# A change to a kernel

A Trainium2 kernel in raw Bass. Each change is traced through the code before it is run; then its result is given, and at the end why.

## The inputs

From the reference program:

~~~python
kernel_name = 'mk_lm_tower_d1_tok_ids1024_r4_3bb9a3'
~~~

The reference program's inputs, by name, type and shape:

~~~text
x: int32 [8, 256]
L0_tok_emb: float32 [7500, 256]
L0_tok_attn_w: float32 [4, 4, 256, 256]
L0_tok_attn_b: float32 [4, 4, 256]
L0_tok_ln_a: float32 [4, 2, 256]
L0_tok_ln_b: float32 [4, 2, 256]
L0_tok_w1: float32 [4, 256, 1024]
L0_tok_b1: float32 [4, 1024]
L0_tok_w2: float32 [4, 1024, 256]
L0_tok_b2: float32 [4, 256]
L0_tok_norm_a: float32 [256]
L0_tok_norm_b: float32 [256]
L0_attn_gamma: float32 [256]
L0_attn_w_qkv: float32 [256, 3072]
L0_attn_w_out: float32 [1024, 256]
L0_attn_pm_k: float32 [16, 16, 64]
L0_attn_pm_v: float32 [16, 16, 64]
L0_ffn_gate_w: float32 [256, 16]
L0_ffn_gate_b: float32 [16]
L0_ffn_ew1: float32 [16, 256, 512]
L0_ffn_ew3: float32 [16, 256, 512]
L0_ffn_ew2: float32 [16, 512, 256]
L0_ffn_sw1: float32 [2, 256, 512]
L0_ffn_sw3: float32 [2, 256, 512]
L0_ffn_sw2: float32 [2, 512, 256]
~~~

## The kernel

This version passes the check below. Parts that the changes do not touch are left out, as marked.

~~~python
import concourse.bass as bass
from concourse import mybir
from contextlib import ExitStack
import numpy as np
F32 = mybir.dt.float32
I32 = mybir.dt.int32
U32 = mybir.dt.uint32
ALU = mybir.AluOpType
ACT = mybir.ActivationFunctionType
AX = mybir.AxisListType
P = 128
B, S, D = 8, 256, 256
NT = S // P
KD = D // P
PAIRS = B // 2
# ... lines 16 to 24 left out
E, TOPK, HID, SHARED = 16, 2, 512, 2
N = B * S
CAP = -(-(N * TOPK * 5) // (E * 4))
HT = HID // P
# ... lines 29 to 32 left out
class Tally:
# ... lines 34 to 38 left out
    def up(self, ins, by=1):
        ins.then_inc(self.sem, by)
        self.n += by
    def wait(self, eng, n=None, t=None):
# ... lines 43 to 46 left out
class SecondNorm:
# ... lines 48 to 57 left out
    def root(self, nc, pool, expo, s, second):
        a = s % 2
        pool.wait_ge(self.s_var, 2 * s + second + 1)
        if second:
            ins = nc.gpsimd.tensor_tensor(self.sd2[a][:], self.den[a][:], expo[:, 1, :], ALU.pow)
        else:
            ins = nc.gpsimd.tensor_tensor(self.sd[a][:], self.mv[a][:, :, 1], expo[:, 0, :], ALU.pow)
        ins.then_inc(self.s_sd, 1)
# ... lines 66 to 107 left out
def embed_and_encoder(nc, io, h, ident, weights, wqkv, wout, norm, normab, gamma, pmk, w_yT, w_qT0, w_kT0):
    JOBS = L * B
    GROUPS = 4
    ctx = ExitStack()
    with ctx:
        sb = lambda name, shape, dt=F32: ctx.enter_context(nc.sbuf_tensor(name, shape, dt))
        pb = lambda name, shape: ctx.enter_context(nc.psum_tensor(name, shape, F32))
        sem = lambda name: ctx.enter_context(nc.semaphore(name))
        cols = [sb(f"cols{i}", [P, COLS]) for i in range(2)]
        rows = [sb(f"rows{i}", [P, 3, D]) for i in range(2)]
# ... lines 118 to 157 left out
        for j in range(JOBS + 2):
            for c in range(GROUPS):
                for n in range(4):
                    use((j, "S", 4 * c + n), n)
                if c == 0:
                    use((j, "v"), 7), use((j - 1, "rT"), 0), use((j - 2, "down", 0), 7)
                if c == 1:
                    use((j - 1, "wo"), 7), use((j + 1, "yT"), 0), use((j - 2, "down", 1), 7)
# ... lines 166 to 169 left out
                jp, cp = divmod(GROUPS * j + c - 1, GROUPS)
                for n in range(4):
                    use((jp, "pt", 4 * cp + n), 4 + n % 2)
                if cp == 0:
                    use((jp, "o"), 6)
                for n, u in enumerate(SECOND.get((j, c), ())):
                    order.append((u, 2 + n % 2))
        place = {u: (b, sum(x == b for _, x in order[:n])) for n, (u, b) in enumerate(order)}
        s_const = sem("s_const")
        s_w2, s_w2c = sem("s_w2"), sem("s_w2c")
        s_rest = sem("s_rest")
        s_idx = sem("s_idx")
        s_gather = [sem(f"s_gather{s}") for s in range(B)]
        s_h = sem("s_h")
        s_w = [sem(f"s_w{i}") for i in range(2)]
        s_wf = [sem(f"s_wf{i}") for i in range(2)]
        s_full = [sem(f"s_full{i}") for i in range(8)]
        s_free = [sem(f"s_free{i}") for i in range(8)]
        s_max, s_rb, s_half, s_step = sem("max_ready"), sem("rb_ready"), sem("half_ready"), sem("dve_step")
        s_yn, s_var, s_sd = ([sem(f"{n}{k}_ready") for k in (1, 2)] for n in ("yn", "var", "sd"))
        NLOAD = 3
        def acquire(pe, u):
            b, n = place[u]
            pe.wait_ge(s_free[b], n + 1)
            return bank[b]
        def filled(ins, u):
            ins.then_inc(s_full[place[u][0]], 1)
        def take(eng, u):
            b, n = place[u]
            eng.wait_ge(s_full[b], n + 1)
            return bank[b]
        def release(ins, u):
            ins.then_inc(s_free[place[u][0]], 1)
        def evacuated(eng, u):
            b, n = place[u]
# ... lines 205 to 211 stand in the diff
            sp.dma_start(pe_sb[:], io["pe"]).then_inc(s_const, 16)
            sp.dma_start(ident[:], io["ident"]).then_inc(s_const, 16)
            sp.dma_start(cols[0][:], io["cols"][0]).then_inc(s_w[0], 16)
            sp.wait_ge(s_gather[0], 16 * NT)
            sp.dma_start(weights[0][:, 0:1024], io["wtok"][0, :, 0:1024]).then_inc(s_w[0], 16)
            sp.dma_start(qmask[:], io["qmask"]).then_inc(s_w[0], 16)
            sp.dma_start(weights[0][:, 1024:2048], io["wtok"][0, :, 1024:2048]).then_inc(s_rest, 16)
            sp.dma_start(rows[0][:], io["rows"][0].partition_broadcast(P)).then_inc(s_rest, 16)
            sp.wait_ge(s_gather[1], 16 * NT)
            sp.dma_start(weights[0][:, 2048:], io["wtok"][0, :, 2048:]).then_inc(s_wf[0], 16)
            for l in range(1, L):
                if l >= 2:
                    evacuated(sp, ((l - 1) * B - 1, "down", 1))
                sp.dma_start(weights[l % 2][:, 0:2048], io["wtok"][l, :, 0:2048]).then_inc(s_w[l % 2], 16)
                sp.dma_start(cols[l % 2][:], io["cols"][l]).then_inc(s_w[l % 2], 16)
                sp.dma_start(rows[l % 2][:], io["rows"][l].partition_broadcast(P)).then_inc(s_w[l % 2], 16)
                sp.dma_start(weights[l % 2][:, 2048:], io["wtok"][l, :, 2048:]).then_inc(s_wf[l % 2], 16)
            sp.dma_start(normab[:], io["normab"].partition_broadcast(P)).then_inc(s_w2c, 16)
            sp.dma_start(gamma[:], io["gamma"]).then_inc(s_w2c, 16)
            sp.dma_start(pmk[:], io["pmk"]).then_inc(s_w2c, 16)
            sp.dma_start(wqkv[:], io["wqkv"]).then_inc(s_w2, 16)
            sp.dma_start(wout[:], io["wout"]).then_inc(s_w2, 16)
        @block.gpsimd
        def _(pool):
            nc.gpsimd.memset(half[:], 0.5).then_inc(s_half, 1)
            nc.gpsimd.memset(expo[:, 0, :], 0.5).then_inc(s_half, 1)
            nc.gpsimd.memset(expo[:, 1, :], -0.5).then_inc(s_half, 1)
            pool.wait_ge(s_idx, 17)
            def gather(tiles):
                for j in tiles:
                    pool.indirect_dma_start(h[:, j // NT, j % NT, :], None, io["emb"],
                                            bass.IndirectOffsetOnAxis(ap=idxu[:, j:j + 1], axis=0)).then_inc(s_gather[j // NT], 16)
            gather(range(2 * NT))
            pool.wait_ge(s_half, 3)
# ... lines 246 to 271 left out
        @block.tensor
        def _(pe):
            pe.wait_ge(s_const, 32)
            def transposed(u, src, ready, n):
                g = acquire(pe, u)
                pe.wait_ge(ready, n)
                for k in range(KD):
                    for i in range(NT):
                        last = pe.transpose(g[:, k * S + i * P:k * S + i * P + P],
                                            src[:, i, k * P:(k + 1) * P], ident[:])
# ... lines 282 to 291 left out
            def feature_major(j, name, n):
                if not real(j):
                    return
                if name == "q":
                    evacuated(pe, (j, "yT"))
# ... lines 297 to 316 left out
            def project_out(j):
                if real(j):
                    evacuated(pe, (j, "o"))
                    token_major(j, "wo", oT, 3)
            def scores(j, c):
                if not real(j):
                    return
                if c == 0:
                    evacuated(pe, (j, "q"))
                    evacuated(pe, (j, "k"))
# ... lines 327 to 335 left out
            def turn_probs(j, c, n):
# ... lines 337 to 339 left out
                evacuated(pe, (j, "S", 4 * c + n))
                p = probs[(4 * c + n) % 8]
                for x in range(2):
                    for kb in range(NT):
                        last = pe.transpose(g[:, (NT * x + kb) * P:(NT * x + kb + 1) * P], p[:, x, kb * P:(kb + 1) * P], ident[:])
                filled(last, (j, "pt", 4 * c + n))
            def pv(j, c):
                if not real(j):
                    return
                if c == 0:
                    acquire(pe, (j, "o"))
                    evacuated(pe, (j, "v"))
                for n in (2, 3):
                    evacuated(pe, (j, "pt", 4 * c + n))
# ... lines 354 to 362 left out
            def ffn_up(j, i):
                if not real(j):
                    return
                if i == 0:
                    evacuated(pe, (j, "y2T"))
# ... lines 368 to 376 left out
            def ffn_down(j, i):
                if not real(j):
                    return
                if i == 0:
                    for n in (0, 2, 3):
                        evacuated(pe, (j, "up", n))
                g = acquire(pe, (j, "down", i))
# ... lines 384 to 386 left out
                filled(last, (j, "down", i))
            def second(u):
                _, n, i = u
                g = acquire(pe, u)
                if n == "yT":
                    pe.wait_ge(norm.s_yn, 1)
                    for k in range(KD):
                        for i in range(NT):
                            last = pe.transpose(g[:, k * S + i * P:k * S + i * P + P], norm.yn[:, i, k * P:(k + 1) * P], ident[:])
                    return filled(last, u)
                if n == "q" and i == 0:
                    pe.wait_ge(s_w2, 32)
                    evacuated(pe, ("w", "yT", 0))
# ... lines 400 to 408 left out
            for j in range(JOBS + 2):
                for c in range(GROUPS):
                    jp, cp = divmod(GROUPS * j + c - 1, GROUPS)
# ... lines 412 to 447 left out
        @block.scalar
        def _(act):
# ... lines 450 to 516 left out
            for j in range(JOBS + 2):
                for c in range(GROUPS):
                    jp, cp = divmod(GROUPS * j + c - 1, GROUPS)
# ... lines 520 to 541 left out
        @block.vector
        def _(dve):
# ... lines 544 to 602 left out
            def v_out(j):
# ... lines 604 to 609 left out
                bv = rows[buf(j)][:, R_BV, :].rearrange("p (n x d) -> p n x d", x=2, d=DK)
# ... lines 611 to 628 left out
            def recips(j):
                if not real(j):
                    return
                evacuated(dve, (j, "S", 15))
# ... lines 633 to 636 left out
            def o_norm(j):
                if not real(j):
                    return
                evacuated(dve, (j, "rT"))
# ... lines 641 to 643 left out
            def bias(j, row):
# ... lines 645 to 647 left out
                step.up(nc.vector.tensor_tensor(h[:, j % B], h[:, j % B],
                                                rows[buf(j)][:, row:row + 1, :].to_broadcast((P, NT, D)), ALU.add))
            def attended(j):
# ... lines 651 to 654 left out
                evacuated(dve, (j, "wo"))
                bias(j, R_BO)
            def fed_forward(j, i):
                if not real(j):
                    return
                u = (j, "down", i)
                g = take(dve, u)
                release(nc.vector.tensor_tensor(h[:, j % B, i, :], h[:, j % B, i, :], g[:, 0:D], ALU.add), u)
                evacuated(dve, u)
# ... lines 664 to 687 left out
            for j in range(JOBS + 2):
                for c in range(GROUPS):
                    jp, cp = divmod(GROUPS * j + c - 1, GROUPS)
# ... lines 691 to 734 left out
def attention_and_shared(nc, io, h, ident, weights, wqkv, wout, norm, normab, gamma, pmk, w_yT, w_qT0, w_kT0,
                         loads, XS, half_of):
    T16 = B * NT
    GR = 4 * B
    UP = SHARED * HT
    HALF = UP // 2
    SLOTS = 2 * UP + 4 * NT
# ... lines 742 to 747 left out
    ctx = ExitStack()
    with ctx:
        sb = lambda name, shape, dt=F32: ctx.enter_context(nc.sbuf_tensor(name, shape, dt))
        sem = lambda name: ctx.enter_context(nc.semaphore(name))
# ... lines 752 to 766 left out
        x_all = sb("x_all", [P, T16, ROW])
        xT = sb("xT_all", [P, KD, N])
        zeros = xT[:, 1, 0:4 * ROW].rearrange("p (r d) -> p r d", r=4)
        tokid = sb("tokid", [P, T16, 1])
        slot_u = [sb(f"slot_u{k}", [P, T16], U32) for k in range(TOPK)]
# ... lines 772 to 779 left out
        keys = sb("keys", [P, T16, E])
        pick = [sb(f"pick{k}", [P, T16, E]) for k in range(TOPK)]
# ... lines 782 to 790 left out
        same = sb("same", [P, P])
        before = sb("before", [P, P])
# ... lines 793 to 804 left out
        slotm = sb("slotm", [P, T16, E])
        work = sb("s_work", [P, T16, E])
        slotf = sb("slotf", [P, T16])
# ... lines 808 to 812 left out
        gT = [weights[0][:, 2048 * a:2048 * (a + 1)].rearrange("p (k s) -> p k s", k=UP) for a in range(2)]
        bank = [ctx.enter_context(nc.psum_tensor(f"w_bank{i}", [P, 512], F32)) for i in range(8)]
# ... lines 815 to 818 left out
        upper = lambda n: ("up", n // (2 * UP), n // UP % 2, n % UP)
# ... lines 820 to 870 left out
        for q in range(EARLY, PAIRS * SLOTS):
            t, n = divmod(q, SLOTS)
            if n < 2 * UP:
                use(("up", t) + divmod(n, UP), ring % 7)
                ring += 1
            elif (n - 2 * UP) % 4 == 0:
                use(("down", t, (n - 2 * UP) // 4), ring % 7)
                ring += 1
            if q == LAST_X:
                use(("xT", B - 1), ring % 7)
                ring += 1
            if q == LAST_LG:
                use(("lg", B - 1), ring % 7)
                ring += 1
            if q == KEYS_AT:
                use(("search",), 7)
        place = {u: (b, sum(x == b for _, x in order[:n])) for n, (u, b) in enumerate(order)}
        assert len(place) == len(order)
        s_full = [sem(f"w_full{i}") for i in range(8)]
        s_free = [sem(f"w_free{i}") for i in range(8)]
        s_const, s_gconst, s_sconst, s_shared, s_zero = (sem(n) for n in ("w_const", "g_const", "s_const", "m_shared", "m_zero"))
        s_max, s_probs, s_expo, s_step = (sem(n) for n in ("w_max", "w_probs_ready", "w_expo", "w_step"))
        s_var, s_rs, s_xn, s_lsub, s_lexp, s_keys = (sem(n) for n in ("g_var", "g_rs_ready", "g_xn", "g_lsub", "g_lexp", "s_keys"))
        s_keysT, s_cnt, s_tot, s_silu = (sem(n) for n in ("s_keysT", "s_cnt", "s_tot", "s_silu"))
        s_tail, s_off, s_slots = sem("s_tail"), sem("s_off"), sem("s_slots")
        def acquire(pe, u):
            b, n = place[u]
            pe.wait_ge(s_free[b], n + 1)
            return bank[b]
        def filled(ins, u):
            ins.then_inc(s_full[place[u][0]], 1)
        def take(eng, u):
            b, n = place[u]
            eng.wait_ge(s_full[b], n + 1)
            return bank[b]
        def release(ins, u):
            ins.then_inc(s_free[place[u][0]], 1)
# ... lines 908 to 914 stand in the diff
            sp.dma_start(pmv[:], io["pmv"]).then_inc(s_const, 16)
            sp.dma_start(gw[:], io["gate_w"]).then_inc(s_gconst, 16)
            sp.dma_start(gb[:], io["gate_b"].partition_broadcast(P)).then_inc(s_gconst, 16)
            sp.dma_start(iota[:], io["iota"].partition_broadcast(P)).then_inc(s_gconst, 16)
            sp.dma_start(tokid[:], io["tokid"]).then_inc(s_gconst, 16)
            sp.dma_start(half_of[:], io["half_of"]).then_inc(s_gconst, 16)
            sp.dma_start(weights[1][:], io["shared"].rearrange("p s n -> p (s n)")).then_inc(s_shared, 16)
            sp.wait_ge(s_zero, 2)
            for r in range(0, E * CAP, 4 * P):
                sp.dma_start(XS[r:r + 4 * P, :].rearrange("(p r) d -> p r d", r=4), zeros).then_inc(s_zero, 16)
            for dst, src in ((same, "same"), (before, "before"), (bits, "bits"), (base, "base")):
                sp.dma_start(dst[:], io[src]).then_inc(s_sconst, 16)
            evacuated(sp, ("v", B - 1, 3))
            for e in range(2):
                loads.up(sp, e)
                loads.down(sp, e)
            sp.wait_ge(loads.s_scat, 16 * TOPK * T16)
            for e in range(2):
                loads.places(sp, e)
        @block.gpsimd
        def _(pool):
            nc.gpsimd.memset(zeros, 0.0).then_inc(s_zero, 1)
            pool.wait_ge(s_zero, 1)
# ... lines 938 to 944 stand in the diff
            for s in range(B + 1):
                if seq(s + 2):
                    norm.root(nc, pool, expo, s + 2, 0)
                if seq(s - 1) and s < B:
                    gate_root(s - 1)
                if seq(s + 2):
# ... lines 951 to 959 stand in the diff
        def _(pe):
            def scores(G):
                s, w, half = G // 4, G % 4 // 2, G % 2
                a = s % 2
                gs = []
                for x in range(2):
                    for j in range(4):
                        if not x:
                            gs.append(acquire(pe, ("S", G, j)))
                        c = 2 * (2 * half + j // 2) + x
                        r = slice(64 * (j % 2), 64 * (j % 2) + 64)
                        last = pe.matmul(gs[j][:, x * KEYS2:(x + 1) * KEYS2], qT[a][r, c, w * P:(w + 1) * P],
                                         kT[a][r, c, w, :], start=True, stop=True)
                        if x:
                            filled(last, ("S", G, j))
            def turn_probs(G, part):
                u = ("pt", G, part)
                g = acquire(pe, u)
                p = probs[G % 2]
                if part == 0:
                    pe.wait_ge(s_probs, G + 1)
                if part < 2:
                    for n in range(4):
                        last = pe.transpose(g[:, n * P:(n + 1) * P], p[:, PM:, 4 * part + n], ident[:])
                else:
                    last = pe.transpose(g[:, 0:P], p[:, 0:PM, :].rearrange("p e n -> p (e n)"), ident[:])
                filled(last, u)
            def pv(G):
                w, half = G % 4 // 2, G % 2
                if G == 0:
                    pe.wait_ge(s_const, 32)
                if half == 0:
                    evacuated(pe, ("v", G // 4, 2 * w))
                    evacuated(pe, ("v", G // 4, 2 * w + 1))
                o = acquire(pe, ("o", G))
                for part in (1, 2):
                    evacuated(pe, ("pt", G, part))
# ... lines 997 to 1003 left out
            def y_T(s):
# ... lines 1005 to 1007 left out
                for k in range(KD):
                    for i in range(NT):
                        last = pe.transpose(g[:, k * S + i * P:k * S + i * P + P], norm.yn[:, i, k * P:(k + 1) * P], ident[:])
                filled(last, u)
            def project(n, s, i):
                u = (n, s, i)
                if n == "q" and i == 0:
                    evacuated(pe, ("yT", s))
# ... lines 1016 to 1022 left out
                else:
                    w, half = divmod(i, 2)
# ... lines 1025 to 1029 left out
            def project_out(s, i):
                u = ("wo", s, i)
                g = acquire(pe, u)
                for half in range(2):
                    evacuated(pe, ("o", 4 * s + 2 * i + half))
# ... lines 1035 to 1037 left out
            def x_T(s):
# ... lines 1039 to 1041 left out
                for k in range(KD):
                    for i in range(NT):
                        last = pe.transpose(g[:, k * S + i * P:k * S + i * P + P], x_all[:, s * NT + i, k * P:(k + 1) * P], ident[:])
                filled(last, u)
            def logits(s):
# ... lines 1047 to 1050 left out
                evacuated(pe, ("xT", s))
# ... lines 1052 to 1057 left out
            def up(u):
                _, t, a, i = u
                e, m = divmod(i, HT)
# ... lines 1061 to 1067 left out
            def down(t, a, i, part):
                u = ("down", t, a)
                if i == 0 and part == 0:
                    acquire(pe, u)
                    evacuated(pe, ("up", t, a, UP - 1))
                g = bank[place[u][0]]
                for k in range(HALF * part, HALF * (part + 1)):
                    e, m = divmod(k, HT)
                    last = pe.matmul(g[:, i * D:(i + 1) * D], gT[a][:, k, i * P:(i + 1) * P], w2[e][:, m, :],
                                     start=(k == 0), stop=(k == UP - 1))
# ... lines 1078 to 1106 left out
                    if 1 <= G <= GR:
                        turn_probs(G - 1, 2)
                    if c == 0 and seq(s - 2):
                        logits(s - 2)
                    if c == 0 and G >= 1:
                        pv(G - 1)
                    ahead(s, c, "C")
                    if c == 0 and seq(s):
                        project("v", s, 2)
                    if c == 1 and seq(s - 1):
                        project_out(s - 1, 1)
                    if c in (2, 3) and seq(s + 1):
                        project("k", s + 1, c)
                    if c > 0 and G <= GR:
                        pv(G - 1)
                    ahead(s, c, "D")
                    if c == 0 and seq(s):
                        project("v", s, 3)
                    if c == 0 and seq(s + 1):
                        y_T(s + 1)
                    if c == 1 and seq(s + 1):
                        project("k", s + 1, 0)
                    if c == 3 and seq(s - 1):
                        x_T(s - 1)
            def selection(q):
                if q == KEYS_AT:
                    acquire(pe, ("search",))
                    pe.wait_ge(s_keys, B)
                    kv = keys[:].rearrange("p (x t) e -> p x (t e)", x=2)
                    for x in range(2):
                        last = pe.transpose(sps[:, x * P:(x + 1) * P], kv[:, x, :], ident[:])
                    last.then_inc(s_keysT, 1)
                    pe.wait_ge(s_sconst, 64)
                if SEARCH_AT <= q < RANK_AT:
# ... lines 1141 to 1154 stand in the diff
                    last.then_inc(s_off, 1)
            sps = bank[7]
            for q in range(EARLY, PAIRS * SLOTS):
                t, n = divmod(q, SLOTS)
                if n < 2 * UP:
                    up(("up", t) + divmod(n, UP))
                else:
                    a, m = divmod(n - 2 * UP, 4)
                    down(t, a, *divmod(m, 2))
                if q == LAST_X:
                    x_T(B - 1)
                if q == LAST_LG:
                    logits(B - 1)
                selection(q)
        @block.scalar
        def _(act):
            def exps(G, j):
                if G >= GR:
                    return
                act.wait_ge(s_max, 4 * G + j + 1)
                g = bank[place["S", G, j][0]]
                for x in range(2):
                    col = 4 * (j // 2) + j % 2 + 2 * x
                    last = nc.scalar.activation(probs[G % 2][:, :, col], g[:, x * KEYS2:(x + 1) * KEYS2], ACT.Exp,
                                                bias=nmax[G % 2][:, col:col + 1], accum_out=rsum[G % 2][:, col:col + 1])
                release(last, ("S", G, j))
            def copy_pt(G, part):
                if not 0 <= G < GR:
                    return
                u = ("pt", G, part)
                g = take(act, u)
                n, to = (4, 4 * part) if part < 2 else (1, 8)
                release(nc.scalar.activation(pts[:, to:to + n, :], g[:, 0:n * P].rearrange("p (n s) -> p n s", n=n), ACT.Copy), u)
            def o_out(G):
# ... lines 1189 to 1200 left out
            def v_out(s, i):
                if seq(s):
                    u = ("v", s, i)
                    w, half = divmod(i, 2)
# ... lines 1205 to 1213 left out
            def x_out(s):
                if seq(s):
                    u = ("xT", s)
                    if s == 0:
                        act.wait_ge(s_zero, 2 + 16 * (E * CAP // (4 * P)))
# ... lines 1219 to 1232 left out
            def silus(u):
                _, t, a, i = u
                n = (2 * t + a) * UP + i
                g = take(act, u)
                if n >= 4:
                    evacuated(act, upper(n - 4))
# ... lines 1239 to 1242 left out
            def stored(t):
                for a in range(2):
                    s = 2 * t + a
                    evacuated(act, ("down", t, a))
                    act.dma_start(io["out"].rearrange("(s i p) d -> s p i d", p=P, i=NT)[s], h[:, s]).then_inc(loads.s_base, 16)
# ... lines 1248 to 1289 left out
            for q in range(EARLY, PAIRS * SLOTS):
                t, n = divmod(q, SLOTS)
                if n < 2 * UP:
                    silus(("up", t) + divmod(n, UP))
# ... lines 1294 to 1300 left out
            stored(PAIRS - 1)
        @block.vector
        def _(dve):
# ... lines 1304 to 1312 left out
            def do(ins):
                step.up(ins)
                step.wait(dve)
            def mask_max(G, j):
# ... lines 1317 to 1322 left out
                do(nc.vector.tensor_tensor(gv, gv, mask[:].to_broadcast((P, 2, KEYS2)), ALU.add))
# ... lines 1324 to 1331 left out
            def norm_probs(G):
# ... lines 1333 to 1335 left out
                evacuated(dve, ("S", G, 3))
                do(nc.vector.reciprocal(rinv[a][:], rsum[a][:]))
# ... lines 1338 to 1353 left out
            def gate_stats(s):
                if seq(s):
                    evacuated(dve, ("wo", s, 1))
                    do(nc.vector.memset(held, 0.0))
                    for i in range(NT):
                        last = nc.vector.bn_stats(g_stats[:, i, :], h[:, s, i, :])
                    do(last)
                    do(nc.vector.memset(held, 0.0))
                    for i in range(NT):
                        last = nc.vector.bn_aggr(g_mv[:, i, :], g_stats[:, i, :])
                    do(last)
# ... lines 1365 to 1373 left out
            def choose(s, part):
# ... lines 1375 to 1377 left out
                if part == 0:
                    evacuated(dve, ("lg", s))
                    do(nc.vector.tensor_reduce(lmax[:], logit[:, j, :], AX.X, ALU.max))
                    nc.vector.tensor_tensor(lsub[:], logit[:, j, :], spread(lmax), ALU.subtract).then_inc(s_lsub, 1)
                if part == 1:
# ... lines 1383 to 1386 left out
                    do(nc.vector.tensor_reduce(lsum[:], lexp[:], AX.X, ALU.add))
                    do(nc.vector.reciprocal(lmax[:], lsum[:]))
                    do(nc.vector.tensor_tensor(lwork[:], lexp[:], spread(lmax), ALU.mult))
                    do(nc.vector.tensor_tensor(score[:], lwork[:], gb[:].to_broadcast((P, NT, E)), ALU.add))
                    for i in range(NT):
                        last = nc.vector.max(top[:, i, :], score[:, i, :])
                    do(last)
                    for i in range(NT):
                        last = nc.vector.max_index(topi[:, i, :], top[:, i, :], score[:, i, :])
                    do(last)
                    do(nc.vector.tensor_copy(topf[:], topi[:]))
                    for k in range(TOPK):
                        do(nc.vector.tensor_tensor(pick[k][:, j, :], iota[:].to_broadcast((P, NT, E)),
                                                   topf[:, :, k:k + 1].to_broadcast((P, NT, E)), ALU.is_equal))
                    do(nc.vector.tensor_tensor(score[:], pick[0][:, j, :], pick[1][:, j, :], ALU.add))
                    do(nc.vector.tensor_tensor(lwork[:], score[:], logit[:, j, :], ALU.mult))
                    do(nc.vector.tensor_scalar(score[:], score[:], 1.0, -NEG, ALU.subtract, ALU.mult))
                    nc.vector.tensor_tensor(keys[:, j, :], lwork[:], score[:], ALU.add).then_inc(s_keys, 1)
            def up_out(u):
                _, t, a, i = u
                n = (2 * t + a) * UP + i
# ... lines 1408 to 1454 left out
                        choose(B - 2, 1)
                    ahead(s, c, "D")
            def count():
                nc.vector.tensor_scalar(junk, keysT, trial[:].bitcast(F32), None, ALU.is_ge, ALU.add, accum_out=cnt[:]).then_inc(s_cnt, 1)
            sps = bank[7]
            def search(q):
                if q == KEYS_AT:
                    dve.wait_ge(s_keysT, 1)
                    do(nc.vector.tensor_copy(keysT, sps[:, 0:2 * P].rearrange("p (x s) -> p x s", x=2)))
                    dve.wait_ge(s_sconst, 64)
                    do(nc.vector.tensor_tensor(trial[:], found[:], bits[:, 0:1], ALU.bitwise_xor))
                    count()
                if SEARCH_AT <= q < RANK_AT:
                    at = q - SEARCH_AT
                    dve.wait_ge(s_tot, at + 1)
                    do(nc.vector.tensor_scalar(passed[:], sps[:, 0:1], float(CAP) - 0.5, -1.0, ALU.is_gt, ALU.mult))
                    do(nc.vector.scalar_tensor_tensor(out=found[:], in0=bits[:, at:at + 1], scalar=passed[:],
                                                      in1=found[:], op0=ALU.bitwise_and, op1=ALU.bitwise_xor))
                    if at + 1 < STEPS:
                        do(nc.vector.tensor_tensor(trial[:], found[:], bits[:, at + 1:at + 2], ALU.bitwise_xor))
                        count()
            def ranked(src):
                for x in range(2):
                    last = nc.vector.tensor_tensor_scan(run[:, x, :], ones[:], src[:, x, :], 0.0, ALU.mult, ALU.add)
                do(last)
                nc.vector.tensor_copy(tot[:], run[:, :, P - 1]).then_inc(s_tail, 1)
            def offsets(n):
                dve.wait_ge(s_off, n)
                do(nc.vector.tensor_copy(off[:, 0:2], sps[:, 0:2]))
                do(nc.vector.tensor_tensor(off[:, 1:2], off[:, 1:2], sps[:, 2:3], ALU.add))
            def rank(q):
                n = q - RANK_AT
                if n == 0:
# ... lines 1488 to 1498 stand in the diff
                    do(last)
                    do(nc.vector.tensor_tensor(eq, eq, run, ALU.mult))
# ... lines 1501 to 1523 stand in the diff
                release(nc.vector.scalar_tensor_tensor(out=h[:, 2 * t + a], in0=g[:].rearrange("p (i d) -> p i d", i=NT),
                                                       scalar=1.0 / SHARED, in1=h[:, 2 * t + a], op0=ALU.mult, op1=ALU.add), u)
            gate_stats(B - 1)
            for q in range(EARLY, PAIRS * SLOTS):
                t, n = divmod(q, SLOTS)
                search(q)
                rank(q)
                if n < 2 * UP:
                    up_out(("up", t) + divmod(n, UP))
                elif n % 4 == 3:
                    down_out(t, (n - 2 * UP) // 4)
                if q == EARLY:
                    gate_norm(B - 1)
                if q == LAST_LG:
                    choose(B - 1, 0)
                    choose(B - 1, 1)
class ExpertLoads:
    def __init__(self, io, XS, we, sb, sem):
        self.io, self.XS, self.we = io, XS, we
        self.rows = [sb(f"xrows{a}", [P, -(-CAP // P), ROW]) for a in range(2)]
        self.s_up = [sem(f"e_up{a}") for a in range(2)]
        self.s_down = [sem(f"e_down{a}") for a in range(2)]
        self.s_rows = [sem(f"e_rows{a}") for a in range(2)]
        self.s_scat, self.s_base = sem("e_scat"), sem("e_base")
    def up(self, sp, e):
        sp.dma_start(self.we[e % 2][:, 0:4 * HID], self.io["experts"][e, :, 0:4 * HID]).then_inc(self.s_up[e % 2], 16)
    def down(self, sp, e):
        sp.dma_start(self.we[e % 2][:, 4 * HID:], self.io["experts"][e, :, 4 * HID:]).then_inc(self.s_down[e % 2], 16)
    def places(self, sp, e):
        full = CAP // P
        a, src = e % 2, self.XS[e * CAP:(e + 1) * CAP, :]
        sp.dma_start(self.rows[a][:, 0:full, :], src[0:full * P, :].rearrange("(i p) d -> p i d", p=P)).then_inc(self.s_rows[a], 16)
        sp.dma_start(self.rows[a][0:CAP - full * P, full, :], src[full * P:, :]).then_inc(self.s_rows[a], 16)
        sp.dma_start(self.rows[a][64:64 + CAP - full * P, full, D:], src[full * P:, D:]).then_inc(self.s_rows[a], 16)
def experts(nc, io, ident, loads, half_of):
    ctx = ExitStack()
# ... lines 1560 to 1566 stand in the diff
        sem = lambda name: ctx.enter_context(nc.semaphore(name))
        we, rows, s_rows = loads.we, loads.rows, loads.s_rows
        w1 = [w[:, 0:KD * HID].rearrange("p (k n) -> p k n", k=KD) for w in we]
        w3 = [w[:, KD * HID:2 * KD * HID].rearrange("p (k n) -> p k n", k=KD) for w in we]
        w2 = [w[:, 2 * KD * HID:].rearrange("p (k n) -> p k n", k=HT) for w in we]
        xeT = [sb(f"xeT{a}", [P, KD, CAP]) for a in range(2)]
        silu = [sb(f"e_silu{i}", [P, CAP]) for i in range(4)]
        gT = [sb(f"e_gT{a}", [P, HT, CAP]) for a in range(2)]
        tokf = sb("e_tokf", [P, RT])
        tok = [sb(f"e_tok{a}", [P, RT], U32) for a in range(3)]
        wcol = [sb(f"e_wcol{a}", [P, RT]) for a in range(3)]
        sums = sb("e_sums", [P, FULL, D])
        rest = sb("e_rest", [P, D // 2])
        scratch = sb("e_scratch", [P, 6])
        bank = [ctx.enter_context(nc.psum_tensor(f"e_bank{i}", [P, 512], F32)) for i in range(8)]
        order = [(0, "xT", k) for k in range(KD)]
        for e in range(E):
            order += [(e, "up", i) for i in range(HT)]
            if e + 1 < E:
                order += [(e + 1, "xT", k) for k in range(KD)]
            order += [(e, "up", i) for i in range(HT, 2 * HT)]
        place = {u: (n % 6, n // 6) for n, u in enumerate(order)}
        s_full = [sem(f"e_full{i}") for i in range(6)]
        s_free = [sem(f"e_free{i}") for i in range(6)]
        s_step, s_tok, s_new, s_done = sem("e_step"), sem("e_tok_ready"), sem("e_new"), sem("e_done")
        s_down, s_rest = sem("e_down_full"), sem("e_rest_full")
        s_old = [sem(f"e_old{i}") for i in range(RT)]
        tokens = io["out"]
        halves = io["out"].rearrange("n (x d) -> (n x) d", x=2)
        def acquire(pe, u):
            b, n = place[u]
            pe.wait_ge(s_free[b], n + 1)
            return bank[b]
        def filled(ins, u):
            ins.then_inc(s_full[place[u][0]], 1)
        def take(eng, u):
            b, n = place[u]
            eng.wait_ge(s_full[b], n + 1)
            return bank[b]
        def release(ins, u):
            ins.then_inc(s_free[place[u][0]], 1)
# ... lines 1608 to 1614 stand in the diff
                if e < E:
                    for k in range(KD):
                        take(sp, (e - 2, "xT", k))
                    sp.wait_ge(s_tok, e - 1)
                    loads.places(sp, e)
            places(2)
            for e in range(E - 1):
                if e and e + 1 < E:
                    sp.wait_ge(s_rest, e)
                    loads.down(sp, e + 1)
                places(e + 3)
                if e + 2 < E:
                    take(sp, (e, "up", 2 * HT - 1))
                    loads.up(sp, e + 2)
        @block.gpsimd
        def _(pool):
            pool.wait_ge(loads.s_base, 16 * B)
            for e in range(E):
                at = lambda i: bass.IndirectOffsetOnAxis(ap=tok[e % 3][:, i:i + 1], axis=0)
                part = lambda i: sums[:, i, :] if i < FULL else rest[:]
                table = lambda i: tokens if i < FULL else halves
                last = lambda i: N - 1 if i < FULL else 2 * N - 1
                pool.wait_ge(s_tok, e + 1)
                if e:
                    pool.wait_ge(s_done, 16 * RT * e)
                for i in range(RT):
                    pool.indirect_dma_start(part(i), None, table(i), at(i),
                                            bounds_check=last(i), oob_is_err=False).then_inc(s_old[i], 16)
                for i in range(RT):
                    pool.wait_ge(s_new, RT * e + i + 1)
                    pool.indirect_dma_start(table(i), at(i), part(i), None,
                                            bounds_check=last(i), oob_is_err=False).then_inc(s_done, 16)
            pool.wait_ge(s_done, 16 * RT * E)
        @block.tensor
        def _(pe):
            def rows_T(e):
                a = e % 2
                pe.wait_ge(s_rows[a], 48 * (e // 2 + 1))
                for k in range(KD):
# ... lines 1654 to 1661 stand in the diff
                m, x = divmod(i, 2)
                if i == 0:
                    pe.wait_ge(loads.s_up[a], 16 * (e // 2 + 1))
                    for k in range(KD):
                        evacuated(pe, (e, "xT", k))
                g = acquire(pe, u)
                for k in range(KD):
                    last = pe.matmul(g[:, 0:CAP], (w1, w3)[x][a][:, k, m * P:(m + 1) * P], xeT[a][:, k, :],
                                     start=(k == 0), stop=(k == KD - 1))
                filled(last, u)
            def down(e):
                a = e % 2
                pe.wait_ge(loads.s_down[a], 16 * (e // 2 + 1))
                for i in range(HT):
                    evacuated(pe, (e, "up", 2 * i + 1))
                if e:
                    pe.wait_ge(s_new, RT * e)
                g = bank[6]
                for i in range(FULL):
                    for k in range(HT):
                        last = pe.matmul(g[:, i * D:(i + 1) * D], gT[a][:, k, i * P:(i + 1) * P],
                                         w2[a][:, k, :], start=(k == 0), stop=(k == HT - 1))
                last.then_inc(s_down, 1)
                g = bank[7]
                for k in range(HT):
                    for x in range(2):
                        last = pe.matmul(g[64 * x:64 * x + 64, 0:D // 2], gT[a][:, k, FULL * P:CAP],
                                         w2[a][:, k, x * (D // 2):(x + 1) * (D // 2)], start=(k == 0), stop=(k == HT - 1))
                last.then_inc(s_rest, 1)
            rows_T(0)
            for e in range(E):
                for i in range(HT):
                    up(e, i)
                if e:
                    down(e - 1)
# ... lines 1697 to 1700 left out
            down(E - 1)
        @block.scalar
        def _(act):
            def rows_out(e):
                u = (e, "xT", 0)
                g = take(act, u)
                release(nc.scalar.activation(xeT[e % 2][:, 0, :], g[:, 0:CAP], ACT.Copy), u)
            def silus(e, m):
                n, u = e * HT + m, (e, "up", 2 * m)
                g = take(act, u)
                if n >= 4:
                    evacuated(act, ((n - 4) // HT, "up", 2 * ((n - 4) % HT) + 1))
                release(nc.scalar.activation(silu[n % 4][:], g[:, 0:CAP], ACT.Silu), u)
# ... lines 1714 to 1719 left out
        @block.vector
        def _(dve):
# ... lines 1722 to 1726 left out
            def rows_out(e):
                a, u = e % 2, (e, "xT", 1)
                g = take(dve, u)
                release(nc.vector.tensor_copy(xeT[a][:, 1, :], g[:, 0:CAP]), u)
                if e:
                    dve.wait_ge(s_tok, e)
                nc.vector.tensor_copy(wcol[e % 3][:], rows[a][:, :, D + 1 + e])
                nc.vector.tensor_copy(tokf[:, 0:FULL], rows[a][:, 0:FULL, D])
                step.up(nc.vector.tensor_scalar(tokf[:, FULL:RT], rows[a][:, FULL:RT, D], 2.0, half_of[:, 0:1], ALU.mult, ALU.add))
                step.wait(dve)
                nc.vector.tensor_copy(tok[e % 3][:], tokf[:]).then_inc(s_tok, 1)
            def up_out(e, m):
                u = (e, "up", 2 * m + 1)
                evacuated(dve, (e, "up", 2 * m))
                g = take(dve, u)
                release(nc.vector.tensor_tensor(gT[e % 2][:, m, :], g[:, 0:CAP], silu[(e * HT + m) % 4][:], ALU.mult), u)
            def add(e):
                w = wcol[e % 3]
                dve.wait_ge(s_down, e + 1)
                for i in range(FULL):
# ... lines 1747 to 1750 left out
                dve.wait_ge(s_old[FULL], 16 * (e + 1))
                nc.vector.scalar_tensor_tensor(out=rest[:], in0=bank[7][:, 0:D // 2], scalar=w[:, FULL:RT],
# ... lines 1753 to 1763 left out
def build(nc, io):
    XS = nc.dram_tensor("expert_rows", [E * CAP, ROW], F32).ap()
    with ExitStack() as ctx:
        sb = lambda name, shape, dt=F32: ctx.enter_context(nc.sbuf_tensor(name, shape, dt))
        sem = lambda name: ctx.enter_context(nc.semaphore(name))
        h = sb("h", [P, B, NT, D])
        ident = sb("ident", [P, P])
# ... lines 1771 to 1781 left out
        loads = ExpertLoads(io, XS, [wqkv[:, a, :] for a in range(2)], sb, sem)
        embed_and_encoder(nc, io, h, ident, weights, wqkv, wout, norm, normab, gamma, pmk, w_yT, w_qT0, w_kT0)
        attention_and_shared(nc, io, h, ident, weights, wqkv, wout, norm, normab, gamma, pmk, w_yT, w_qT0, w_kT0,
                             loads, XS, half_of)
        experts(nc, io, ident, loads, half_of)
def layout(x):
# ... lines 1788 to 1799 left out
    t["rows"] = np.stack([ab[:, 2], ab[:, 3], g["L0_tok_b2"]], axis=1)
# ... lines 1801 to 1805 left out
    t["ident"] = np.eye(P, dtype=np.float32)
# ... lines 1807 to 1823 left out
    same = e[:, None] == e[None, :]
# ... lines 1825 to 1827 left out
    t["base"] = (e * CAP - 1 - E * CAP).astype(np.float32).reshape(P, 1)
# ... lines 1829 to 1832 left out
def declare(nc, arrays):
    io = {k: nc.dram_tensor(f"in_{k}", a.shape, mybir.dt.from_np(a.dtype), kind="ExternalInput").ap()
          for k, a in arrays.items()}
    io["out"] = nc.dram_tensor("out_0", OUT[0], F32, kind="ExternalOutput").ap()
# ... lines 1837 to 1845 left out
~~~

## The check

Each version is built for the chip and then run in the instruction-level simulator with its race detector on. The run must end, and the outputs must be finite and agree with the reference within bounds. A version can fail by a data race, a semaphore race, a deadlock, NaN or inf, wrong values, a read of memory that it has not written, or a refusal by the build. The simulator fills memory that was never written with NaN and refuses most reads of bytes that still belong to an earlier tile.

## Change 1, to the kernel above

~~~diff
--- before.py
+++ after.py
@@ -205,7 +205,7 @@
             eng.wait_ge(s_free[b], n + 2)
         real = lambda j: 0 <= j < JOBS
         buf = lambda j: (j // B) % 2
-        block = ctx.enter_context(nc.Block())
+        block = ctx.enter_context(nc.Block(no_gpsimd_drain=True))
         @block.sync
         def _(sp):
             sp.dma_start(idx[:], io["idx"]).then_inc(s_idx, 16)
@@ -908,7 +908,7 @@
         def evacuated(eng, u):
             b, n = place[u]
             eng.wait_ge(s_free[b], n + 2)
-        block = ctx.enter_context(nc.Block())
+        block = ctx.enter_context(nc.Block(no_gpsimd_drain=True))
         @block.sync
         def _(sp):
             sp.dma_start(mask[:], io["mask"]).then_inc(s_const, 16)
@@ -938,7 +938,10 @@
             nc.gpsimd.memset(zeros[:, :, D:D + 1], float(4 * N)).then_inc(s_zero, 1)
             nc.gpsimd.memset(expo[:, 0, :], 0.5).then_inc(s_expo, 1)
             nc.gpsimd.memset(expo[:, 1, :], -0.5).then_inc(s_expo, 1)
-            pool.wait_ge(s_expo, 2)
+            for a in range(2):
+                pool.wait_ge(s_expo, 2 + a)
+                nc.gpsimd.memset(loads.rows[a][64:P, CAP // P, 0:D], 0.0).then_inc(s_expo, 1)
+            pool.wait_ge(s_expo, 4)
             def gate_root(s):
                 pool.wait_ge(s_var, s + 1)
                 nc.gpsimd.tensor_tensor(g_rs[:], g_ve[:], expo[:, 1, :], ALU.pow).then_inc(s_rs, 1)
@@ -951,9 +954,13 @@
                     norm.root(nc, pool, expo, s + 2, 1)
             gate_root(B - 1)
             pool.wait_ge(s_zero, 2 + 16 * (E * CAP // (4 * P)))
-            pool.wait_ge(s_slots, 1)
-            for j in range(T16):
-                for k in range(TOPK):
+            begin = {8: ("down", PAIRS - 2, 1)}
+            begin.update({14 + 6 * i: ("up", PAIRS - 1) + divmod(4 + 5 * i, UP) for i in range(3)})
+            for k in range(TOPK):
+                pool.wait_ge(s_slots, k + 1)
+                for j in range(T16):
+                    if T16 * k + j in begin:
+                        evacuated(pool, begin[T16 * k + j])
                     pool.indirect_dma_start(XS, bass.IndirectOffsetOnAxis(ap=slot_u[k][:, j:j + 1], axis=0), x_all[:, j, :], None,
                                             bounds_check=E * CAP - 1, oob_is_err=False).then_inc(loads.s_scat, 16)
         @block.tensor
@@ -1141,14 +1148,14 @@
                     pe.wait_ge(s_cnt, q - SEARCH_AT + 1)
                     pe.matmul(sps[:, 0:1], same[:], cnt[:], start=True, stop=True).then_inc(s_tot, 1)
                 n = q - RANK_AT
-                if n == 2:
+                if n == 0:
                     pe.wait_ge(s_tail, 1)
                     pe.matmul(sps[:, 0:1], same[:], cnt[:], start=True, stop=True).then_inc(s_off, 1)
-                if n in (6, 10):
-                    pe.wait_ge(s_tail, 2 if n == 6 else 3)
+                if n in (2, 5):
+                    pe.wait_ge(s_tail, 2 if n == 2 else 3)
                     pe.matmul(sps[:, 0:2], before[:], tot[:], start=True, stop=True)
                     pe.matmul(sps[:, 2:3], same[:], tot[:, 0:1], start=True, stop=True).then_inc(s_off, 1)
-                if n == 13:
+                if n == 7:
                     pe.wait_ge(s_tail, 4)
                     for x in range(2):
                         last = pe.transpose(sps[:, x * P:(x + 1) * P], slots[:, x, :], ident[:])
@@ -1488,11 +1495,11 @@
                     nc.vector.tensor_scalar(gt, keysT, found[:].bitcast(F32), None, ALU.is_gt, ALU.add, accum_out=cnt[:]).then_inc(s_tail, 1)
                     do(nc.vector.tensor_scalar(eq, keysT, found[:].bitcast(F32), None, ALU.is_equal))
                     do(nc.vector.tensor_scalar(asg, keysT, NEG, None, ALU.is_gt))
-                if n == 3:
+                if n == 1:
                     dve.wait_ge(s_off, 1)
                     do(nc.vector.tensor_scalar(need[:], sps[:, 0:1], -1.0, float(CAP), ALU.mult, ALU.add))
                     ranked(eq)
-                if n == 7:
+                if n == 3:
                     offsets(2)
                     for x in range(2):
                         last = nc.vector.tensor_scalar(run[:, x, :], run[:, x, :], off[:, x:x + 1], need[:, 0:1], ALU.add, ALU.is_le)
@@ -1501,23 +1508,21 @@
                     do(nc.vector.tensor_tensor(keep, gt, eq, ALU.add))
                     do(nc.vector.tensor_tensor(keep, keep, asg, ALU.mult))
                     ranked(keep)
-                if n == 11:
+                if n == 6:
                     offsets(3)
                     for x in range(2):
                         last = nc.vector.tensor_scalar(run[:, x, :], run[:, x, :], off[:, x:x + 1], base[:, 0:1], ALU.add, ALU.add)
                     do(last)
                     do(nc.vector.tensor_tensor(run, run, keep, ALU.mult))
                     nc.vector.tensor_scalar(slots, run, float(E * CAP), None, ALU.add).then_inc(s_tail, 1)
-                if n == 14:
+                if n == 8:
                     dve.wait_ge(s_off, 4)
                     do(nc.vector.tensor_copy(slotm[:], sps[:, 0:2 * P].rearrange("p (t e) -> p t e", e=E)))
                     for k in range(TOPK):
                         do(nc.vector.tensor_tensor(work[:], slotm[:], pick[k][:], ALU.mult))
                         do(nc.vector.tensor_reduce(slotf[:], work[:], AX.X, ALU.add))
-                        ins = nc.vector.tensor_copy(slot_u[k][:], slotf[:])
-                        if k < TOPK - 1:
-                            do(ins)
-                    ins.then_inc(s_slots, 1)
+                        nc.vector.tensor_copy(slot_u[k][:], slotf[:]).then_inc(s_slots, 1)
+                        dve.wait_ge(s_slots, k + 1)
             def down_out(t, a):
                 u = ("down", t, a)
                 g = take(dve, u)
@@ -1560,7 +1565,6 @@
     RT = -(-CAP // P)
     FULL = CAP // P
     REST = CAP - FULL * P
-    ROWS = [P] * FULL + [REST]
     assert REST == 64
     with ctx:
         sb = lambda name, shape, dt=F32: ctx.enter_context(nc.sbuf_tensor(name, shape, dt))
@@ -1608,7 +1612,7 @@
         def evacuated(eng, u):
             b, n = place[u]
             eng.wait_ge(s_free[b], n + 2)
-        block = ctx.enter_context(nc.Block())
+        block = ctx.enter_context(nc.Block(no_gpsimd_drain=True))
         @block.sync
         def _(sp):
             def places(e):
@@ -1654,8 +1658,7 @@
                     u = (e, "xT", k)
                     g = acquire(pe, u)
                     for i in range(RT):
-                        last = pe.transpose(g[:, i * P:i * P + ROWS[i]], rows[a][0:ROWS[i], i, k * P:(k + 1) * P],
-                                            ident[0:ROWS[i], 0:ROWS[i]])
+                        last = pe.transpose(g[:, i * P:(i + 1) * P], rows[a][:, i, k * P:(k + 1) * P], ident[:])
                     filled(last, u)
             def up(e, i):
                 a, u = e % 2, (e, "up", i)
~~~

### Trace

**1. Hunks in order.**
- Three `nc.Block()` calls gain `no_gpsimd_drain=True`.
- Pool, attention block: two memsets into `loads.rows[a][64:P, 2, 0:256]`, counted on `s_expo`, whose wait goes from 2 to 4.
- Pool scatter loop: `k` becomes the outer loop, `s_slots` is waited at `k + 1`, and four `evacuated(pool, ...)` waits on `s_free` are added.
- PE selection: steps move from n = 2, 6, 10, 13 to 0, 2, 5, 7, on bank 7 (`sps`).
- DVE rank: steps move from 3, 7, 11, 14 to 1, 3, 6, 8. `s_slots` now rises once per `k`, with a DVE wait after each.
- Experts: `ROWS` is removed. The `rows_T` transposes now take all 128 partitions of each row tile.

Constants: CAP = 20480/64 = 320, FULL = 2, RT = 3, REST = 64, UP = 8, SLOTS = 24, T16 = 16, PAIRS·SLOTS = 96.

**2. Block flag.** What can GpSimd leave unfinished at a block's end once its drain is gone?
- Experts: the last line is `pool.wait_ge(s_done, 16 * RT * E)`, and every old-row load precedes a store that is counted there through `s_new`.
- Attention: the scatters are counted on `loads.s_scat`, and SP waits for `16 * TOPK * T16` = 512 before the block can end. The memsets are met by the `s_zero` and `s_expo` waits. The visible roots signal `s_sd` and `s_rs`.
- Embed: the gathers signal `s_gather` and the memsets are waited through `s_half`. The tail of the Pool stream is left out, as are the DVE lines that consume the roots. `root` attaches `s_sd` to the instruction itself, so a consumer is ordered by the completion of that instruction. That part cannot be traced further.

**3. New memsets.** With a = 0, `pool.wait_ge(s_expo, 2)` needs both expo memsets, then the memset brings the count to 3. With a = 1 the wait is 3 and the count becomes 4, and `wait_ge(s_expo, 4)` follows. Each new increment is issued after the previous count was met, so no threshold has two possible sets of increments. Operands: SBUF, partitions 64..127, slot 2, columns 0..255, inside a tile of shape `[P, 3, ROW]`. GpSimd may write SBUF.

**4. Do the memsets race with the row loads?** `places` writes `[:, 0:2, :]`, then `[0:64, 2, :]`, then `[64:128, 2, D:]`. The memset covers `[64:128, 2, 0:D]`, which none of these touches. The zeros therefore survive all 16 experts, and no load order can disturb them.

**5. `rows_T`.** Before, i = 2 read 64 partitions with a 64×64 identity. Now it reads `rows[a][:, 2, k*P:(k+1)*P]` with the full `ident`. Output columns are 256..383, in a 512-column bank. Who writes partitions 64..127 at columns 0..255? Only the step 3 memsets.

Ordering: Pool waits `s_expo` at 4, then issues the scatters. They raise `s_scat`, SP waits for 512 and issues `places`, which raises `s_rows`, and PE waits at 48 for the first use of each buffer. That chain holds independently of the block's drain.

The rest of the tile is loaded: slots 0 and 1 fully, slot 2 partitions 0..63. All values entering the product with the identity are finite. The copies take `g[:, 0:CAP]`, columns 0..319, so columns 320..383 are never consumed. The reuse guard on `rows` is unchanged: SP takes both xT units of e − 2 and waits `s_tok`, and the added bytes are never rewritten.

**6. Moved rank steps, semaphore counts.** With R = RANK_AT, PE runs its up/down work before `selection(q)`, while DVE runs `rank(q)` before `up_out`.
- DVE n=0 raises `s_tail` to 1; PE n=0 waits 1 and raises `s_off` to 1.
- DVE n=1 waits `s_off` 1, reads `sps`, and `ranked(eq)` brings `s_tail` to 2.
- PE n=2 waits 2; `s_off` becomes 2.
- DVE n=3 `offsets(2)`, `ranked(keep)`: `s_tail` 3.
- PE n=5 waits 3; `s_off` 3.
- DVE n=6 `offsets(3)`, slots: `s_tail` 4.
- PE n=7 waits 4; `s_off` 4.
- DVE n=8 waits 4.

Each DVE wait names a PE step at an earlier q. PE n=0 waits on a same-q DVE instruction, but DVE issues that before its own `up_out(R)`, and needs only PE work through R − 1 to get there. No cycle closes. The old code reached n = 14 inside the loop, so n = 8 exists too.

**7. Bank 7 and operands under the new spacing.** Could PE overwrite `sps` while DVE reads it? The n=0 matmul waits `s_tail` 1, issued after the last search read passed `do`. The n=2 matmuls wait `s_tail` 2, behind the `do` on `need`. n=5 waits 3, behind `offsets(2)`; n=7 waits 4, behind `offsets(3)`. `tot` is rewritten at DVE n=3 only after `s_off` 2, when PE has read it. `gt`, whose instruction carries `s_tail` rather than `step`, is read at n=3 after `s_off` 1, which implies `s_tail` 1. Each n=2 matmul is a single start/stop product, so the zero-region rule the Trainium skill states on its PSUM page costs nothing: clearing bits does not erase data. Other ring units use `ring % 7`, never bank 7.

**8. Slots.** For k=0, `slot_u[0]` raises `s_slots` to 1 and DVE waits 1 before overwriting `slotf`. For k=1 the count is 2 and DVE waits 2. Pool's k=0 trips read only `slot_u[0]` after count 1, and its k=1 trips wait 2. Everything earlier in DVE order, including the keys chain, precedes count 1 as before.

**9. Scatter throttles.** Indices 8, 14, 20, 26 map to ("down",2,1), ("up",3,0,4), ("up",3,1,1), ("up",3,1,6). All have the key forms used in `order`. `evacuated` waits `s_free[b]` ≥ n+2, reached when that unit is released even if it is the bank's last. A later release needs PE's `acquire`, which waits on that count first. Can Pool stalls feed back? DVE's last root comes from `gate_root(B - 1)`, issued before the loop, and the SP loads the shared units need precede SP's `s_scat` wait. The printed PE, ACT and DVE loops wait on no scatter, so there is no deadlock.

**10. Scatter order.** All 32 pairs (k, j) are still issued: first trip (0,0), trip 16 (1,0), last (1,15). The XS rows come from distinct slots, `s_zero` still guards the zero fill, and `s_scat` still totals 512.

**11. Weighing.** No fault follows from the printed lines. The riskiest new read is partitions 64..127 of the partial row tile, closed by the memset with `pool.wait_ge(s_expo, 4)` and the `s_scat`/`s_rows` chain. What remains open is the dropped drain at the end of the embed block, where the Pool tail is left out. The forecast is a pass.

Verdict before the run: it passes the check (chance of passing: 83 in 100).

### Result

The version passed the check. It also gave the right result on a Trainium2 chip.

## Why change 1 passed

A near version failed with a data race:

~~~text
RaceCondition: Serialization hazard (Pool instruction with Q7 core 4 writing SBUF partitions 64-79 then Pool instruction with Q7 core 0 writing SBUF partitions 64-79): the earlier instruction is Pool instruction #102 and engine Pool is only synchronized with Pool instructions through #99 when the current instruction issues; two Q7 cores both reading, or both writing, the same 16 SBUF partitions at the same time can corrupt data and hang the Pool engine (seen on trn2 hardware). Make the Pool engine wait for the earlier instruction's completion before it issues the current one.
Earlier instruction:
[cut]
~~~

From that version to this one:

~~~diff
--- before.py
+++ after.py
@@ -940,4 +940,5 @@
             nc.gpsimd.memset(expo[:, 1, :], -0.5).then_inc(s_expo, 1)
             for a in range(2):
+                pool.wait_ge(s_expo, 2 + a)
                 nc.gpsimd.memset(loads.rows[a][64:P, CAP // P, 0:D], 0.0).then_inc(s_expo, 1)
             pool.wait_ge(s_expo, 4)
~~~

The riskiest spot is the pair of new Pool memsets on `loads.rows[a][64:P, CAP // P, 0:D]`. They start at partition 64, so Q7 core 0 writes partitions 64-79. The memset just before, `expo[:, 1, :]`, starts at partition 0, so core 4 writes those partitions there. The bytes differ, but the 16 partitions are the same.

The deciding rule comes from the message: two cores both writing the same 16 partitions at once is a hazard unless Pool waits for the earlier instruction's completion. The Trainium skill's GPSIMD page supplies the ground: consecutive Pool instructions are no barrier between cores, and completion gates only what waits on the semaphore.

`pool.wait_ge(s_expo, 2 + a)` closes it. At a = 0 it waits for 2, both expo memsets. Each core takes its instructions in order, so the earlier `zeros` memsets are finished too. At a = 1 the count 3 includes the first rows memset. `pool.wait_ge(s_expo, 4)` orders what follows.

The near version differs only by lacking that wait. Its message names core 4 then core 0 on partitions 64-79, with #102 unsynchronized (Pool through #99 only). The pair is likely the second expo memset and the first rows memset.

The trace in hindsight. The forecast was right. The trace did not name the real risk, though. Step 3 quoted the deciding wait and counted it correctly (2, then 3, then 4), but used it only to show that "no threshold has two possible sets of increments"; it did not ask which Q7 core writes partitions 64-79. Step 11 put the weight on the unwritten-memory read instead, which step 5 closes soundly. Step 2 left open the Pool tail of the first block, a left-out part; the pass finds no fault there in the runs made.

To carry over. When a Pool compute instruction starting at a nonzero partition is added after one starting at partition 0, and both write (or both read) some of the same 16 partitions, check that Pool waits for the earlier one's completion, even when the bytes written are disjoint.
